# A change to a kernel

A Trainium2 kernel in Tile for eight cores. Each change is traced through the code before it is run; then its result is given, and at the end why.

## The inputs

From the reference program:

~~~python
kernel_name = 'mk_macaron_d1_jaxref_r2_359466'
~~~

The reference program's inputs, by name, type and shape, before any split over the cores:

~~~text
L0_attn_x: bfloat16 [8, 2048, 512]
L0_attn_Wa: bfloat16 [512, 512]
L0_attn_Wx: bfloat16 [512, 512]
L0_attn_ba: bfloat16 [512]
L0_attn_bx: bfloat16 [512]
L0_attn_Lam: bfloat16 [512]
L0_ffn_Wq: bfloat16 [512, 512]
L0_ffn_routers: bfloat16 [255, 512]
L0_ffn_leaf_keys: bfloat16 [256, 512]
L0_ffn_leaf_values: bfloat16 [256, 512]
L0_ffn_Wout_w: bfloat16 [512, 512]
L0_ffn_Wout_b: bfloat16 [512]
~~~

## The kernel

This version passes the check below.

~~~python
import math
from contextlib import ExitStack
import ml_dtypes
import numpy as np
import concourse.bass as bass
import concourse.tile as tile
from concourse import mybir
from concourse.libnrt import (
    PhysicalAddress,
    get_dma_mask_from_physical,
    logical_to_physical_core_id,
)
dt = mybir.dt
A = mybir.AluOpType
F = mybir.ActivationFunctionType
BF, FH, F32, I32 = dt.bfloat16, dt.float16, dt.float32, dt.int32
T = 2048
D = 512
EPS = 1e-5
LN8 = math.log(8.0)
CHUNKS = [256, 512, 512, 512, 256]
SUBS = [[256], [256, 256], [256, 256], [256, 256], [128, 128]]
FAR = 512
LAT = 0.2
def input_shard_spec():
    return {"L0_attn_x": (("core_a", "core_b", "hbm"), None, None)}
def _bitrev(v, bits):
    r = 0
    for _ in range(bits):
        r = (r << 1) | (v & 1)
        v >>= 1
    return r
def _tables():
    pa = np.zeros((128, 128), np.float32)
    pb = np.zeros((128, 128), np.float32)
    for l in range(7):
        for p in range(2**l):
            pa[2**l - 1 + _bitrev(p, l), 2**l + p] = 1.0
    for p in range(128):
        pb[_bitrev(p, 7), p] = 1.0
    p8 = np.zeros((256, 256), np.float32)
    s = 2.0**-9
    for p in range(128):
        left, right = _bitrev(p, 8), _bitrev(p + 128, 8)
        p8[left, p] = s
        p8[right, p] = s
        p8[right, 128 + p] = s
        p8[left, 128 + p] = -s
    ident = np.eye(128, dtype=np.float32)
    tab = np.concatenate([ident, pa, pb, p8[:128], p8[128:]], axis=1)
    return tab.astype(ml_dtypes.bfloat16)
class Buf:
    def __init__(self, pool, tag, shape, dtype, cap, tile_=None):
        self.pool, self.tag, self.shape, self.dtype, self.cap = pool, tag, shape, dtype, cap
        self.t = tile_
        self.users = 0
        self.placed = self.fixed = tile_ is not None
    def __getitem__(self, ix):
        if self.t is None:
            self.t = self.pool.tile(list(self.shape), self.dtype, name=self.tag, tag=self.tag, bufs=self.cap)
        return self.t[ix]
ORDER = (
    "17V 0w 0w 0w 0w 18V 25T 21T 26V 68T 22V 19T 69V 23T 0w 0w 24A 20V 86P 87A 27V 85A 88V 29V 89T 28V 44T 30A 31V "
    "48T 33V 45A 46T 32V 54T 34V 47V 35T 49V 55V 37T 36V 66A 41T 65V 38V 39T 42V 50T 40V 52T 51V 72T 43V 70T 73V "
    "90T 53A 71V 67V 225T 219P 221A 91V 92V 113V 218A 93V 60T 94V 220P 226V 95V 96V 97V 98V 80T 99A 61V 100A 223T "
    "63A 102V 101P 62V 222T 103V 224V 56T 104V 227V 250V 105V 228V 106V 229V 107V 230V 74T 108V 231V 57V 76T 110T "
    "232V 82T 109V 233V 58V 111T 0w 235A 237A 112V 236A 59V 118T 234A 120T 64V 119V 239P 122T 121V 125A 116T 238P "
    "123V 126A 114T 78T 117V 127P 115V 240V 77V 124A 84P 75A 128T 241V 406T 242V 129V 243V 130V 402P 399A 244V 131V "
    "404T 245V 401A 407V 132V 246V 400P 133V 247T 405V 248T 134V 431V 135T 408V 249V 136A 403T 137V 139P 255T 140V "
    "409V 138V 410V 145T 411V 256V 253T 146A 412V 262V 149T 161A 413V 254V 257T 150A 414V 162V 261P 417A 259T 415A "
    "258V 418A 155T 416A 260V 263P 153T 156A 420V 81V 143T 264A 419P 147T 79V 154A 144A 265T 421V 168V 148A 580P "
    "585T 582V 159A 266V 422V 267V 583A 423V 160V 587T 169P 268V 424V 163A 586V 269V 425V 581A 270V 164V 426V 141T "
    "588V 271V 584T 427V 142A 612V 428T 589V 429T 590V 157A 272T 591V 430V 251T 158P 273A 151T 592V 252V 434T 593V "
    "276P 274V 152A 275V 165A 432T 166V 440T 594V 435V 277P 433V 436T 595V 167V 441V 438T 437V 596A 173P 284T 170V "
    "443V 174V 278T 445A 180V 175P 598A 439V 290T 181P 599A 182V 279A 444V 286T 185V 597A 83V 294A 601P 171V 292T "
    "763V 762A 176V 761P 291A 764V 600P 287A 288T 177V 442V 293A 183V 602V 172V 446T 603V 295V 285A 305P 282T 178V "
    "289A 447V 604V 179V 300A 280T 605V 303P 448V 306V 184A 283A 449V 606V 186T 450V 301V 187T 304P 281A 451V 607V "
    "452V 298A 608V 609T 188V 453T 296A 610T 189V 766T 190V 454A 611V 299P 297V 615T 456V 767V 458P 191V 302A 768V "
    "613T 789V 192V 621T 616V 614V 455P 193V 619T 622V 617T 194V 620V 457P 765T 195V 618V 626P 196A 471T 769V 625V "
    "309V 624V 310P 463T 315V 623A 307V 467T 308P 472A 316V 311V 464A 317V 461T 329P 197A 319V 479A 312P 459T 199V "
    "468A 198V 325V 318P 462A 480V 320P 473T 326V 460A 323V 330P 477A 627T 313V 327P 465T 475A 324V 478P 314V 628V "
    "321V 366A 474A 332T 328V 322P 476V 466A 486V 331T 629V 365A 333V 469T 200V 487P 770V 630V 364A 334V 201V 771V "
    "631V 363A 335V 202V 772V 632V 481A 336V 368T 203V 773V 633V 337V 204V 774V 470A 338V 205V 339V 634T 775A 206V "
    "482P 367T 340V 369V 776A 635V 207T 208T 0w 342A 209V 341A 637P 636V 483A 210T 638V 344V 777V 639V 212T 343P "
    "211V 778P 650T 484P 345V 370V 779V 346V 371V 780V 347V 372V 781V 644T 348V 373V 782V 349V 485P 374V 783V 213A "
    "350V 375V 490V 642T 651A 376V 351V 496V 352T 353T 784V 648T 504V 214P 497P 489V 377A 652T 505V 643A 494V 491P "
    "645A 546V 654T 502V 658A 510P 498V 653A 503P 646T 659V 655A 506V 499P 786T 545A 640T 488V 495P 647A 511V 354V "
    "507P 378A 492V 357T 660A 667P 547V 379V 641A 493V 355T 380V 500V 661P 358A 513T 508V 656A 356V 501P 649A 381V "
    "509V 514V 657V 359P 512T 662A 549T 382V 665V 668P 544V 515V 383V 785V 384V 548T 516V 550V 787T 385V 517V 551V "
    "788V 518V 552V 386V 796T 666P 553V 519V 387V 790T 388T 520V 792T 554V 791V 797V 389T 798T 521V 555V 793V 390A "
    "794T 556V 802V 523A 799V 393T 522A 795V 663P 803A 800V 391T 525V 801A 557V 394V 558A 524P 804T 0w 0w 0w 0w "
    "559A 392V 664A 560P 805V 561V 395P 526V 806V 562V 527V 807V 563V 528V 808V 564V 529V 809V 565V 530V 810V 566V "
    "531V 811T 567V 533T 812V 569T 568V 815P 816V 570T 532V 669V 672P 534T 571V 535A 673V 572T 813V 670P 674V 538T "
    "671V 573A 679V 536T 814P 539A 689V 680V 675V 574T 692P 537A 677V 825T 575A 540P 676V 817T 685V 678P 690A 829T "
    "826A 683V 576P 694T 686V 691P 684V 681V 726P 819T 695V 818A 687V 682P 693T 830A 827T 696V 833A 688V 727P 831T "
    "697V 725V 820A 698V 834V 730T 828A 699V 728V 835A 700V 842P 701V 832A 702V 729T 836V 821T 704A 731V 844V 843P "
    "732V 703A 823T 0w 0w 0w 0w 845V 822A 733V 705V 706V 824A 734V 707V 735V 837A 708V 736V 709V 839A 737V 838P "
    "710V 738V 711V 739A 840V 712V 740A 714T 713V 841A 742P 741V 715T 716V 743V 717T 744V 745V 746V 719T 747V 718V "
    "847P 720A 748V 849V 846P 750T 749V 856V 751T 0w 721P 852V 857V 848P 752V 869A 864V 853P 755T 850V 865V 854V "
    "851P 753T 902A 858V 756A 866P 855V 862V 859P 871T 754A 868V 860V 863P 867V 899A 872V 861V 757P 870T 873V 904T "
    "874V 900P 875V 901P 876V 905V 877V 906V 903T 0w 0w 0w 0w 0w 0w 0w 0w 878V 907V 879V 908V 880A 909V 910V 911V "
    "912V 913A 881V 882V 914P 915V 883V 884V 916V 885V 917V 886V 918V 887V 919V 888V 920V 890T 889V 921V 891T 923T "
    "922V 892A 924T 925A 893T 926T 894A 927A 895P 928P "
)
class Plan:
    def __init__(self):
        self.ops = []
        self.stage = "prep"
        self.w, self.r = {}, {}
    def op(self, engs, fn, r=(), w=(), table=None, bias=0.0):
        o = dict(i=len(self.ops), stage=self.stage, engs=engs, fn=fn, table=table, bias=bias, deps=set(), succ=[])
        def norm(items):
            return [(it, None) if isinstance(it, Buf) else it for it in items]
        def over(d, b, part):
            m = d.get(id(b), {})
            return [e for p, e in m.items() if part is None or p is None or p == part]
        r, w = norm(r), norm(w)
        for b, p in r:
            for e in over(self.w, b, p):
                o["deps"].update(e)
        for b, p in w:
            for e in over(self.w, b, p) + over(self.r, b, p):
                o["deps"].update(e)
        for b, p in r:
            self.r.setdefault(id(b), {}).setdefault(p, set()).add(o["i"])
        for b, p in w:
            if p is None:
                self.r[id(b)] = {}
                self.w[id(b)] = {None: {o["i"]}}
            else:
                self.r.get(id(b), {}).pop(p, None)
                self.w.setdefault(id(b), {})[p] = {o["i"]}
        o["deps"].discard(o["i"])
        o["bufs"] = list({id(b): b for b, _ in r + w}.values())
        for b in o["bufs"]:
            b.users += 1
        self.ops.append(o)
        return o
    def ordered(self):
        return [(self.ops[int(w[:-1])], w[-1]) for w in ORDER.split()]
def kernel(tc, ins, outs):
    nc = tc.nc
    eng = {"V": nc.vector, "A": nc.scalar, "P": nc.gpsimd, "T": nc.tensor, "S": nc.sync}
    PE, S = nc.tensor, nc.scalar
    x = ins["L0_attn_x"]
    out = outs[0]
    table = nc.inline_tensor(_tables(), name="own_tables")
    nch = len(CHUNKS)
    starts = [sum(CHUNKS[:k]) for k in range(nch)]
    far = FAR
    recv = nc.dram_tensor("own_recv", [7, far, D], BF)
    pl = Plan()
    op = pl.op
    def v2(n):
        return 0.07 + n * 0.00053
    def v4(n):
        return 0.07 + n * 0.00027
    def v1(n):
        return 0.07 + n * 0.00105
    def ap(n):
        return (n + 61) / 1200.0 + 0.02
    def asb(n):
        return (n + 112) / 1200.0 + 0.02
    def pt2(n):
        return 0.1 + n * 0.002
    def pts(n):
        return 0.2 + n * 0.00083
    def mm_(n, cnt=1):
        return cnt * max(0.027, n / 2000.0)
    with (
        tc.sbuf_pool(name="const", bufs=1) as cp,
        tc.sbuf_pool(name="work", bufs=1) as wp,
        tc.psum_pool(name="ps", bufs=1) as pp,
    ):
        def const(name, shape, d):
            return Buf(cp, name, shape, d, 1, cp.tile(list(shape), d, name=name))
        tab = const("tab", [128, 896], BF)
        identh = const("identh", [128, 128], FH)
        GTc = const("GTc", [128, 4, 256], BF)
        Wa = const("Wa", [128, 4, D], BF)
        Wx = const("Wx", [128, 4, D], BF)
        M = const("M", [128, 2, D], BF)
        Mc = const("Mc", [128, 2, D], BF)
        rm = const("rm", [128, 2], FH)
        onesd = const("onesd", [128, 1], BF)
        krow = const("krow", [1, 128], BF)
        vec = const("vec", [128, 3, 4], BF)
        hba = const("hba", [128, 4], F32)
        hbx = const("hbx", [128, 4], F32)
        cexp = const("cexp", [128, 4], F32)
        quarter = const("quarter", [128, 1], F32)
        ident = tab[:, 0:128]
        njf = (T - far) // 128
        near = [cp.tile([128, njf, D], BF, name="near%d" % r) for r in range(1, 6)]
        warm = pp.tile([128, 512], F32, name="warm", tag="warm", bufs=1)
        def keep_warm():
            PE.matmul(warm[:], lhsT=onesd[:, 0:1].broadcast_to([128, 128]), rhs=onesd[:, 0:1].broadcast_to([128, 512]), start=True, stop=True)
        def big(tag, cap, d=BF):
            return Buf(wp, tag, [128, 4, 512], d, cap)
        def sm(tag, n, cap, d=F32):
            return Buf(wp, tag, [128, n], d, cap)
        def ps(d=F32, n=512):
            return Buf(pp, "ps", [128, n], d, 7)
        xab = [Buf(wp, "xx", None, BF, 2, wp.tile([128, max(njf, 12), 512], BF, name="x%d" % i, tag="xx", bufs=2)) for i in range(2)]
        xs, xoff = [], []
        at_j = [0, 0]
        for k in range(nch):
            i = 0 if at_j[0] + CHUNKS[k] // 128 <= 8 and at_j[1] == 0 else 1
            xs.append(xab[i])
            xoff.append(at_j[i])
            at_j[i] += CHUNKS[k] // 128
        assert max(at_j) <= 12
        Wq = Buf(wp, "tr", None, BF, 2, wp.tile([128, 4, 512], BF, name="Wq", tag="tr", bufs=2))
        rt = Buf(wp, "ti", None, BF, 2, wp.tile([128, 4, 512], BF, name="rt", tag="ti", bufs=2))
        Wo = Buf(wp, "xn", None, BF, 2, wp.tile([128, 4, 512], BF, name="Wo", tag="xn", bufs=2))
        brow = Buf(wp, "y", None, BF, 2, wp.tile([1, D], BF, name="brow", tag="y", bufs=2))
        for b in [Wq, rt, Wo, brow] + xab:
            b.placed = b.fixed = False
        def ld(q, done, buf, part, dst, src):
            eng[q].dma_start(out=dst, in_=src)
            op({"D%d" % len(pl.ops): done + 0.8}, lambda e: None, w=[(buf, part) if part is not None else buf])
        def ldx(q, done, k):
            C, s0 = CHUNKS[k], starts[k]
            ld(q, done, xs[k], "c%d" % k, xs[k][:, xoff[k] : xoff[k] + C // 128, :], x[0, s0 : s0 + C, :].rearrange("(j p) d -> p j d", p=128))
        ld("S", 2.5, rt, "r0", rt[0:127, 0, :], ins["L0_ffn_routers"][0:127, :])
        ld("A", 2.5, tab, None, tab[:, :], table[:, :])
        ld("S", 3.0, rt, "r1", rt[:, 1, :], ins["L0_ffn_routers"][127:255, :])
        ldx("A", 3.5, 0)
        ld("S", 5.0, Wq, None, Wq[:, :, :], ins["L0_ffn_Wq"].rearrange("(b p) d -> p b d", p=128))
        ld("A", 6.0, rt, "lv", rt[:, 2:4, :], ins["L0_ffn_leaf_values"].rearrange("(b p) d -> p b d", p=128))
        ld("S", 7.0, Wo, None, Wo[:, :, :], ins["L0_ffn_Wout_w"].rearrange("(b p) d -> p b d", p=128))
        with nc.allow_non_contiguous_dma("small vectors"):
            for i, nm in enumerate(("L0_attn_ba", "L0_attn_bx", "L0_attn_Lam")):
                ld("P", 9.0, vec, i, vec[:, i, :], ins[nm].rearrange("(b p) -> p b", p=128))
        ld("P", 9.0, brow, None, brow[:, :], ins["L0_ffn_Wout_b"].rearrange("(o d) -> o d", o=1))
        ldx("S", 9.0, 1)
        ld("A", 10.0, Wa, None, Wa[:, :, :], ins["L0_attn_Wa"].rearrange("(b p) d -> p b d", p=128))
        ld("A", 11.5, Wx, None, Wx[:, :, :], ins["L0_attn_Wx"].rearrange("(b p) d -> p b d", p=128))
        for k in range(2, nch):
            ldx("S", 11.5 + 1.5 * (k - 1), k)
        op({"V": 0.3}, lambda e: (e.memset(krow[:, :], 2.0**-8), e.memset(onesd[:, :], 1.0 / D), e.memset(quarter[:, :], 0.25)), w=[krow, onesd, quarter])
        def copy(e, dst, src):
            if e is S:
                e.copy(dst, src)
            else:
                e.tensor_copy(dst, src)
        op({"V": 0.11}, lambda e: e.tensor_copy(identh[:, :], ident), r=[tab], w=[identh])
        wmv = sm("wmv", 4, 1)
        rT = Buf(wp, "t", [128, 4, 256], BF, 3)
        for b in range(4):
            p_ = ps()
            def f(e, b=b, p_=p_):
                e.matmul(p_[:, 0:128], lhsT=rt[0:127, 0, b * 128 : (b + 1) * 128], rhs=tab[0:127, 128:256], start=True, stop=True)
                e.matmul(p_[:, 128:256], lhsT=rt[:, 1, b * 128 : (b + 1) * 128], rhs=tab[:, 256:384], start=True, stop=True)
            op({"T": mm_(128, 4)}, f, r=[(rt, "r0"), (rt, "r1"), tab], w=[p_], bias=50)
            op({"A": ap(256), "V": v1(256)}, lambda e, b=b, p_=p_: copy(e, rT[:, b, :], p_[:, 0:256]), r=[p_], w=[(rT, b)], bias=50)
        junkw = Buf(wp, "B", [128, 512], BF, 2)
        for b in range(4):
            op({"V": 0.3}, lambda e, b=b: e.tensor_scalar(junkw[:, :], Wq[:, b, :], -1.0 / D, 0.0, A.mult, A.add, accum_out=wmv[:, b : b + 1]), r=[(Wq, b)], w=[(wmv, b), junkw], bias=50)
            def g(e, b=b):
                if e is S:
                    e.activation(Wq[:, b, :], Wq[:, b, :], F.Identity, bias=wmv[:, b : b + 1])
                else:
                    e.tensor_scalar(Wq[:, b, :], Wq[:, b, :], wmv[:, b : b + 1], None, A.add)
            op({"V": 0.26, "A": asb(512) + 0.09}, g, r=[(Wq, b), (wmv, b)], w=[(Wq, b)], bias=50)
        for b in range(4):
            p_ = ps()
            def f(e, b=b, p_=p_):
                for q in range(4):
                    e.matmul(p_[:, 0:256], lhsT=Wq[:, q, b * 128 : (b + 1) * 128], rhs=rT[:, q, :], start=(q == 0), stop=(q == 3))
            op({"T": mm_(256, 5)}, f, r=[Wq, rT], w=[p_], bias=50)
            op({"A": ap(256), "V": v1(256)}, lambda e, b=b, p_=p_: copy(e, GTc[:, b, :], p_[:, 0:256]), r=[p_], w=[(GTc, b)], bias=50)
        op({"V": 0.1}, lambda e: e.memset(GTc[:, :, 0:1], 1.0 / D), w=[GTc])
        lvT = Buf(wp, "t", [128, 4, 256], BF, 3)
        for b in range(4):
            p_ = ps()
            def f(e, b=b, p_=p_):
                for h in range(2):
                    e.matmul(p_[:, 0:256], lhsT=rt[:, 2 + h, b * 128 : (b + 1) * 128], rhs=tab[:, 384 + h * 256 : 640 + h * 256], start=(h == 0), stop=(h == 1))
            op({"T": mm_(256, 3)}, f, r=[(rt, "lv"), tab], w=[p_])
            op({"A": ap(256), "V": v1(256)}, lambda e, b=b, p_=p_: copy(e, lvT[:, b, :], p_[:, 0:256]), r=[p_], w=[(lvT, b)])
        WoT = big("s", 2)
        mst = sm("mst", 12, 1)
        mmv = sm("mmv", 4, 1)
        for h in range(2):
            p_ = ps(BF, 1024)
            def f(e, h=h, p_=p_):
                for bb in range(2):
                    for o in range(4):
                        b = 2 * h + bb
                        e.transpose(p_[:, bb * 512 + o * 128 : bb * 512 + (o + 1) * 128], Wo[:, o, b * 128 : (b + 1) * 128], ident)
            op({"T": mm_(128, 8)}, f, r=[Wo, tab], w=[p_])
            op({"V": 0.6, "A": ap(1024)}, lambda e, h=h, p_=p_: copy(e, WoT[:, 2 * h : 2 * h + 2, :], p_[:, :].rearrange("p (b c) -> p b c", b=2)), r=[p_], w=[(WoT, h)])
        for h in range(2):
            p_ = ps()
            def f(e, h=h, p_=p_):
                for b in range(4):
                    e.matmul(p_[:, :], lhsT=lvT[:, b, h * 128 : (h + 1) * 128], rhs=WoT[:, b, :], start=(b == 0), stop=(b == 3 and h == 1))
                if h == 0:
                    e.matmul(p_[:, :], lhsT=krow[:, :], rhs=brow[:, :], start=False, stop=True)
            op({"T": mm_(512, 5)}, f, r=[lvT, WoT, krow, brow], w=[p_])
            def g(e, h=h, p_=p_):
                e.bn_stats(mst[:, 6 * h : 6 * h + 6], p_[:, :])
                e.bn_aggr(mmv[:, 2 * h : 2 * h + 2], mst[:, 6 * h : 6 * h + 6])
            op({"V": 0.75}, g, r=[p_], w=[(mst, h), (mmv, h)])
            op({"V": 0.65}, lambda e, h=h, p_=p_: e.tensor_scalar(Mc[:, h, :], p_[:, :], mmv[:, 2 * h : 2 * h + 1], None, A.subtract), r=[p_, (mmv, h)], w=[(Mc, h)])
            op({"A": ap(512), "V": v1(512)}, lambda e, h=h, p_=p_: copy(e, M[:, h, :], p_[:, :]), r=[p_], w=[(M, h)], bias=-10)
        op({"V": 0.07}, lambda e: e.tensor_copy(rm[:, :], mmv[:, 0:4].rearrange("p (b t) -> p b t", t=2)[:, :, 0]), r=[mmv], w=[rm])
        l1, l2 = sm("l1", 4, 1), sm("l2", 4, 1)
        def f(e):
            e.tensor_scalar(hba[:, :], vec[:, 0, :], 0.5, None, A.mult)
            e.tensor_scalar(hbx[:, :], vec[:, 1, :], 0.5, None, A.mult)
            e.tensor_scalar(l2[:, :], vec[:, 2, :], 0.0, -0.5 * LN8, A.min, A.add)
        op({"V": 0.21}, f, r=[vec], w=[hba, hbx, l2])
        def f(e):
            e.activation(l1[:, :], vec[:, 2, :], F.Abs)
            e.activation(l1[:, :], l1[:, :], F.Exp, scale=-1.0)
            e.activation(l1[:, :], l1[:, :], F.Ln, bias=1.0)
        op({"A": 3.5}, f, r=[vec], w=[l1], bias=-20)
        op({"V": 0.07}, lambda e: e.tensor_tensor(cexp[:, :], l2[:, :], l1[:, :], A.subtract), r=[l1, l2], w=[cexp])
        def rsqrt(v, n, tag, out, scale):
            y = sm(tag + "y", 4, 2)
            a = sm(tag + "a", 4, 2)
            k1 = math.sqrt(3.0 * scale / 8.0)
            c = {"V": 0.08}
            op(c, lambda e: e.tensor_scalar(y[:, :n].bitcast(I32), v[:, :n].bitcast(I32), -0.5, float(0x5F3759DF), A.mult, A.add), r=[v], w=[y])
            op(c, lambda e: e.scalar_tensor_tensor(a[:, :n], y[:, :n], k1, v[:, :n], A.mult, A.mult), r=[y, v], w=[a])
            op(c, lambda e: e.tensor_tensor(a[:, :n], a[:, :n], y[:, :n], A.mult), r=[a, y], w=[a])
            op(c, lambda e: e.scalar_tensor_tensor(a[:, :n], a[:, :n], -10.0 * scale / 8.0 / k1, a[:, :n], A.add, A.mult), r=[a], w=[a])
            op(c, lambda e: e.scalar_tensor_tensor(out[:, 0, :n] if len(out.shape) == 3 else out[:, :n], a[:, :n], 15.0 * scale / 8.0, y[:, :n], A.add, A.mult), r=[a, y], w=[(out, 0)])
        def squares(C, src, off, parts):
            nj = C // 128
            small = C <= 256
            sq = Buf(wp, "sqs" if small else "sq", [128, 4, 256 if small else 512], BF, 2)
            def fn(e, b):
                a = src[:, b, off : off + C]
                if e is S:
                    e.activation(sq[:, b, :C], a, F.Square)
                else:
                    e.tensor_tensor(sq[:, b, :C], a, a, A.mult)
            for b in range(4):
                op({"P": pt2(C), "A": asb(C), "V": v2(C)}, lambda e, b=b: fn(e, b), r=[(src, q) for q in parts(b)], w=[(sq, b)])
            s2 = ps()
            def g(e):
                for j in range(nj):
                    for b in range(4):
                        e.matmul(s2[:, j : j + 1], lhsT=sq[:, b, j * 128 : (j + 1) * 128], rhs=onesd[:, :], start=(b == 0), stop=(b == 3))
            op({"T": 0.027 * 4 * nj}, g, r=[sq, onesd], w=[(s2, "sq")])
            return s2
        def stage_xT(k):
            nj = CHUNKS[k] // 128
            xt = xs[k]
            xT = big("xT", 2)
            for h in range((nj + 1) // 2):
                w = min(2, nj - h * 2)
                p_ = ps(BF, 1024)
                def f(e, h=h, w=w, p_=p_):
                    for jj in range(w):
                        for b in range(4):
                            e.transpose(p_[:, b * 256 + jj * 128 : b * 256 + (jj + 1) * 128], xt[:, xoff[k] + 2 * h + jj, b * 128 : (b + 1) * 128], ident)
                op({"T": mm_(128, 4 * w)}, f, r=[(xt, "c%d" % k), tab], w=[p_])
                def g(e, h=h, w=w, p_=p_):
                    copy(e, xT[:, :, h * 256 : h * 256 + w * 128], p_[:, :].rearrange("p (b c) -> p b c", b=4)[:, :, : w * 128])
                op({"V": 0.07 + w * 0.27, "A": ap(512 * w)}, g, r=[p_], w=[(xT, h)])
            return xT
        def variance(ms, m, nj, tag):
            v = sm(tag, 4, 2)
            op({"V": 0.08}, lambda e: e.scalar_tensor_tensor(v[:, :nj], m[:, :nj], -1.0, m[:, :nj], A.mult, A.mult), r=[m], w=[v])
            op({"V": 0.08}, lambda e: e.scalar_tensor_tensor(v[:, :nj], ms[:, :nj], EPS, v[:, :nj], A.add, A.add), r=[(ms, "sq"), v], w=[v])
            return v
        def gate(C, xT, off, parts, sqparts, tag):
            nj = C // 128
            s2 = squares(C, xT, off, sqparts)
            zs = []
            m3 = sm("m" + tag, 4, 2)
            for h in range((nj + 1) // 2):
                z = ps()
                zs.append(z)
                w = min(2, nj - 2 * h)
                def f(e, h=h, w=w, z=z):
                    for jj in range(w):
                        j = 2 * h + jj
                        for b in range(4):
                            e.matmul(z[:, jj * 256 : (jj + 1) * 256], lhsT=xT[:, b, off + j * 128 : off + (j + 1) * 128], rhs=GTc[:, b, :], start=(b == 0), stop=(b == 3))
                op({"T": mm_(256, 4 * w)}, f, r=[(xT, q) for q in parts(h)] + [GTc], w=[z])
                op({"V": 0.08}, lambda e, h=h, w=w, z=z: e.tensor_copy(m3[:, 2 * h : 2 * h + w], z[:, :].rearrange("p (j n) -> p j n", j=2)[:, :w, 0]), r=[z], w=[(m3, h)])
            v = variance(s2, m3, nj, "v" + tag)
            hr = sm("hr" + tag, 4, 3)
            rsqrt(v, nj, "r" + tag, hr, 0.5)
            return zs, hr, m3
        def tree(C, zs, hr):
            nj = C // 128
            t = Buf(wp, "t", [128, 4, 256], FH, 3)
            f_ = Buf(wp, "f", [128, 4, 2, 128], FH, 2)
            U = Buf(wp, "U", [128, 4, 256], FH, 2)
            ua = Buf(wp, "ua", [128, 4, 64], FH, 2)
            ub = Buf(wp, "ub", [128, 4, 64], FH, 2)
            for j in range(nj):
                op({"A": ap(256) + 0.09}, lambda e, j=j: e.activation(t[:, j, :], zs[j // 2][:, (j % 2) * 256 : (j % 2 + 1) * 256], F.Tanh, scale=hr[:, j : j + 1]), r=[zs[j // 2], hr], w=[(t, j)], table="gen")
            for i, sg in ((0, -1.0), (1, 1.0)):
                op({"P": pts(nj * 128), "V": v4(nj * 128)}, lambda e, i=i, sg=sg: e.tensor_scalar(f_[:, :nj, i, :], t[:, :nj, 0:128], sg, 1.0, A.mult, A.add), r=[t], w=[(f_, i)])
            cur = f_
            for l in range(1, 7):
                n = 2**l
                dst = U if l == 6 else (ua if l % 2 else ub)
                def g(e, n=n, dst=dst, cur=cur):
                    c = f_[:, :nj, :, 1] if cur is f_ else cur[:, :nj, 0:n]
                    e.tensor_tensor(
                        dst[:, :nj, 0 : 2 * n].rearrange("p j (s n) -> p j s n", s=2),
                        c.unsqueeze(2).broadcast_to([128, nj, 2, n]),
                        f_[:, :nj, :, n : 2 * n],
                        A.mult,
                    )
                op({"V": v2(nj * 2 * n)}, g, r=[cur if cur is f_ else (cur, "a"), f_], w=[(dst, "a")])
                cur = dst
            op({"V": v2(nj * 128)}, lambda e: e.tensor_tensor(U[:, :nj, 128:256], U[:, :nj, 0:128], t[:, :nj, 128:256], A.mult), r=[(U, "a"), t], w=[(U, "b")])
            UT = Buf(wp, "UT", [128, 2, 512], FH, 2)
            p_ = ps(FH, 1024)
            for h in range(2):
                def g(e, h=h):
                    for j in range(nj):
                        e.transpose(p_[:, h * 512 + j * 128 : h * 512 + (j + 1) * 128], U[:, j, h * 128 : (h + 1) * 128], identh[:, :])
                op({"T": mm_(128, nj)}, g, r=[(U, "ab"[h]), identh], w=[(p_, h)])
            op({"A": ap(2 * C), "V": 0.07 + 2 * C * 0.00053}, lambda e: copy(e, UT[:, :, :C], p_[:, :].rearrange("p (h c) -> p h c", h=2)[:, :, :C]), r=[p_], w=[UT])
            return UT
        def stage_ffn1(k, xT):
            C = CHUNKS[k]
            nj = C // 128
            zs, hr, m = gate(C, xT, 0, lambda h: [h], lambda b: [None], "1")
            UT = tree(C, zs, hr)
            nm = sm("nm", 4, 3, BF)
            op({"V": 0.08}, lambda e: e.tensor_scalar(nm[:, :nj], m[:, :nj], -1.0, None, A.mult), r=[m], w=[nm])
            st = ps()
            def f(e):
                for j in range(nj):
                    for h in range(2):
                        e.matmul(st[:, j : j + 1], lhsT=UT[:, h, j * 128 : (j + 1) * 128], rhs=rm[:, h : h + 1], start=(h == 0), stop=(h == 1))
            op({"T": 0.027 * 2 * nj}, f, r=[UT, rm], w=[st], bias=-15)
            mean1 = sm("mean1", 4, 4)
            op({"V": 0.08}, lambda e: e.tensor_tensor(mean1[:, :nj], st[:, :nj], nm[:, :nj], A.subtract), r=[st, nm], w=[mean1], bias=-15)
            x1T = big("x1T", 4)
            for b in range(4):
                p_ = ps()
                def f(e, b=b, p_=p_):
                    for h in range(2):
                        e.matmul(p_[:, :C], lhsT=Mc[:, h, b * 128 : (b + 1) * 128], rhs=UT[:, h, :C], start=(h == 0), stop=False)
                    for j in range(nj):
                        e.matmul(p_[:, j * 128 : (j + 1) * 128], lhsT=nm[:, j : j + 1].broadcast_to([128, 128]), rhs=ident, start=False, stop=(j == nj - 1))
                op({"T": mm_(C, 3)}, f, r=[Mc, UT, nm, tab], w=[p_])
                op({"V": v1(C)}, lambda e, b=b, p_=p_: e.tensor_tensor(x1T[:, b, :C], p_[:, :C], xT[:, b, :C], A.add), r=[p_, xT], w=[(x1T, (b, q)) for q in range(len(SUBS[k]))])
            s2 = squares(C, x1T, 0, lambda b: [(b, q) for q in range(len(SUBS[k]))])
            v = sm("v2", 4, 2)
            op({"V": 0.08}, lambda e: e.tensor_scalar(v[:, :nj], s2[:, :nj], 1.0, EPS, A.mult, A.add), r=[(s2, "sq")], w=[v])
            rb = Buf(wp, "rb", [128, 4], BF, 2)
            rsqrt(v, nj, "r2", rb, 1.0)
            bc = ps()
            def f(e):
                for j in range(nj):
                    e.matmul(bc[:, j * 128 : (j + 1) * 128], lhsT=rb[:, j : j + 1].broadcast_to([128, 128]), rhs=ident, start=True, stop=True)
            op({"T": mm_(128, nj)}, f, r=[rb, tab], w=[bc])
            B = Buf(wp, "B", [128, 512], BF, 2)
            op({"A": ap(C), "V": v1(C)}, lambda e: copy(e, B[:, :C], bc[:, :C]), r=[bc], w=[B])
            xn = big("xn", 2, FH)
            for h in range(4):
                op({"V": v2(C), "P": pt2(C)}, lambda e, h=h: e.tensor_tensor(xn[:, h, :C], x1T[:, h, :C], B[:, :C], A.mult), r=[(x1T, (h, q)) for q in range(len(SUBS[k]))] + [B], w=[(xn, h)])
            return dict(x1T=x1T, xn=xn, mean1=mean1)
        ys = []
        def stage_lru(k, f1):
            C = CHUNKS[k]
            xn, x1T = f1["xn"], f1["x1T"]
            tr, ti = big("tr", 2, FH), big("ti", 2, FH)
            at = tr
            s = big("s", 2, FH)
            yt = big("y", 2, FH)
            x2T = x1T
            for W, hb_, dst in ((Wa, hba, tr), (Wx, hbx, ti)):
                for m in range(4):
                    p_ = ps()
                    def f(e, m=m, p_=p_, W=W):
                        for b in range(4):
                            e.matmul(p_[:, :C], lhsT=W[:, b, m * 128 : (m + 1) * 128], rhs=xn[:, b, :C], start=(b == 0), stop=(b == 3))
                    op({"T": mm_(C, 4)}, f, r=[W, xn], w=[p_])
                    op({"A": ap(C) + 0.09}, lambda e, m=m, p_=p_, hb_=hb_, dst=dst: e.activation(dst[:, m, :C], p_[:, :C], F.Tanh, bias=hb_[:, m : m + 1], scale=0.5), r=[p_, hb_], w=[(dst, m)], table="gen")
            for m in range(4):
                op({"A": asb(C) + 0.09}, lambda e, m=m: e.activation(at[:, m, :C], tr[:, m, :C], F.Exp, bias=cexp[:, m : m + 1], scale=-0.5 * LN8), r=[(tr, m), cexp], w=[(at, m)], table="gen")
                op({"P": pt2(C), "V": v2(C)}, lambda e, m=m: e.tensor_tensor(s[:, m, :C], at[:, m, :C], at[:, m, :C], A.mult), r=[(at, m)], w=[(s, m)])
            op({"A": asb(4 * C) + 0.09}, lambda e: e.activation(s[:, :, :C], s[:, :, :C], F.Sqrt, bias=quarter[:, :], scale=-0.25), r=[s, quarter], w=[s], table="sqrt")
            for h in range(2):
                hs = slice(2 * h, 2 * h + 2)
                op({"P": pts(2 * C), "V": v4(2 * C)}, lambda e, hs=hs: e.tensor_scalar(ti[:, hs, :C], ti[:, hs, :C], 1.0, 1.0, A.mult, A.add), r=[(ti, 2 * h), (ti, 2 * h + 1)], w=[(ti, 2 * h), (ti, 2 * h + 1)])
                op({"V": v2(2 * C), "P": pt2(2 * C)}, lambda e, hs=hs: e.tensor_tensor(ti[:, hs, :C], ti[:, hs, :C], xn[:, hs, :C], A.mult), r=[(ti, 2 * h), (ti, 2 * h + 1), xn], w=[(ti, 2 * h), (ti, 2 * h + 1)])
            for m in range(4):
                op({"V": v2(C), "P": pt2(C)}, lambda e, m=m: e.tensor_tensor(s[:, m, :C], s[:, m, :C], ti[:, m, :C], A.mult), r=[(s, m), (ti, m)], w=[(s, m)])
            off = 0
            for si, c in enumerate(SUBS[k]):
                for m in range(4):
                    def f(e, m=m, off=off, c=c):
                        if off:
                            init = yt[:, m, off - 1 : off]
                        elif k:
                            init = ys[k - 1][:, m, CHUNKS[k - 1] - 1 : CHUNKS[k - 1]]
                        else:
                            init = 0.0
                        e.tensor_tensor_scan(yt[:, m, off : off + c], at[:, m, off : off + c], s[:, m, off : off + c], init, A.mult, A.add)
                    prev = [(yt, (m, si - 1))] if si else ([(ys[k - 1], (m, len(SUBS[k - 1]) - 1))] if k else [])
                    op({"V": 0.07 + c * 0.0021}, f, r=[(at, m), (s, m)] + prev, w=[(yt, (m, si))])
                    op({"V": v2(c), "P": pt2(c)}, lambda e, m=m, off=off, c=c: e.tensor_tensor(x2T[:, m, off : off + c], x1T[:, m, off : off + c], yt[:, m, off : off + c], A.add), r=[(yt, (m, si))], w=[(x2T, (m, si))])
                off += c
            ys.append(yt)
            return x2T
        def stage_ffn2(k, si, off, f1, x2T):
            C = SUBS[k][si]
            nj = C // 128
            mine = [(x2T, (b, si)) for b in range(4)]
            j0 = off // 128
            mean1 = f1["mean1"]
            zs, hr, _ = gate(C, x2T, off, lambda h: [(b, si) for b in range(4)], lambda b: [(b, si)], "3")
            UT = tree(C, zs, hr)
            o = Buf(wp, "o", [128, max(map(max, SUBS)) // 128, 512], BF, 4)
            for j in range(nj):
                p_ = ps()
                def f(e, j=j, p_=p_):
                    for h in range(2):
                        e.matmul(p_[:, :], lhsT=UT[:, h, j * 128 : (j + 1) * 128], rhs=M[:, h, :], start=(h == 0), stop=False)
                    for b in range(4):
                        e.matmul(p_[:, b * 128 : (b + 1) * 128], lhsT=x2T[:, b, off + j * 128 : off + (j + 1) * 128], rhs=ident, start=False, stop=(b == 3))
                op({"T": mm_(512, 3)}, f, r=[UT, M, tab] + mine, w=[p_])
                def g(e, j=j, p_=p_):
                    if e is S:
                        e.activation(o[:, j, :], p_[:, :], F.Identity, bias=mean1[:, j0 + j : j0 + j + 1])
                    else:
                        e.tensor_scalar(o[:, j, :], p_[:, :], mean1[:, j0 + j : j0 + j + 1], None, A.add)
                op({"A": ap(512) + 0.09, "V": v1(512) + 0.06}, g, r=[p_, mean1], w=[(o, j)])
            return o
        stack = ExitStack()
        link = {}
        opened = Buf(None, "opened", None, None, 9, 0)
        def open_link(e):
            for i in range(2):
                near.append(wp.tile([128, max(njf, 12), D], BF, name="near%d" % (6 + i), tag="xx", bufs=2))
            link["cc"] = stack.enter_context(
                tc.collective(
                    replica_groups=[list(range(8))],
                    shared_outs=[recv[:, :, :]] + [t[:] for t in near],
                    sems=sum(len(z) for z in SUBS),
                    entry_for_body_only=False,
                )
            )
        if True:
            outq = Buf(None, "outq", None, None, 9, 0)
            def send(k, s0, C, o):
                nj = C // 128
                def f(e):
                    cc = link["cc"]
                    for arm in tc.SwitchCoreId([mybir.EngineType.Pool, mybir.EngineType.SP], n=128):
                        rank = arm.logical % 8
                        base = arm.logical - rank
                        me = int(arm)
                        if rank == 0:
                            if k == 0:
                                cc.wait_entry_barrier(synchronizes=[])
                            inc = 0
                            for r in range(1, 8):
                                src = logical_to_physical_core_id(base + r)
                                inc += bin(get_dma_mask_from_physical(src, me)).count("1")
                            if s0 < far:
                                acquire = [recv[:, s0 : s0 + C, :]]
                            else:
                                jj = (s0 - far) // 128
                                acquire = [t[:, jj : jj + nj, :] for t in near]
                            cc.wait_inc(cc.sems[k], inc, acquire=acquire)
                            nc.sync.dma_start(
                                out=out[0, s0 : s0 + C, :].rearrange("(j p) d -> p j d", p=128),
                                in_=o[:, :nj, :],
                            )
                            if s0 < far:
                                nc.sync.dma_start(out=out[1:8, s0 : s0 + C, :], in_=recv[:, s0 : s0 + C, :])
                            else:
                                for r in range(7):
                                    nc.sync.dma_start(
                                        out=out[r + 1, s0 : s0 + C, :].rearrange("(j p) d -> p j d", p=128),
                                        in_=near[r][:, jj : jj + nj, :],
                                    )
                        else:
                            dst = logical_to_physical_core_id(base)
                            pa = PhysicalAddress.from_phys(dst, node_id=arm.pa.node_id)
                            if s0 < far:
                                there = recv[rank - 1, s0 : s0 + C, :].rearrange("(j p) d -> p j d", p=128)
                            else:
                                there = near[rank - 1][:, (s0 - far) // 128 : (s0 - far) // 128 + nj, :]
                            cc.remote_dma(
                                there,
                                o[:, :nj, :],
                                remote_sem=cc.sems[k],
                                pid=pa.pnc,
                                routing_id=pa.rid,
                                dma_engine_mask=get_dma_mask_from_physical(me, dst),
                            )
                b = Buf(None, "sent%d" % k, None, None, 9, 0)
                op({"P": 0.5}, f, r=[o, opened], w=[b], bias=30)
                b2 = Buf(None, "arrived%d" % k, None, None, 9, 0)
                op({"snd": 2.2}, lambda e: None, r=[b], w=[b])
                op({"L%d" % k: 3.4 + 3.0 * C / 512}, lambda e: None, r=[b], w=[b2])
                op({"out": (16.2 if s0 < far else 11.8) * C / 512}, lambda e: None, r=[b2], w=[outq])
            ns = 0
            xTs = []
            for k in range(nch):
                pl.stage = "ln1.%d" % k
                xTs.append(stage_xT(k))
            pl.stage = "open"
            op({"P": 0.5}, open_link, w=[xab[0], xab[1], opened])
            for k in range(nch):
                xT = xTs[k]
                pl.stage = "ffn1.%d" % k
                f1 = stage_ffn1(k, xT)
                pl.stage = "lru.%d" % k
                x2T = stage_lru(k, f1)
                off = 0
                for si, c in enumerate(SUBS[k]):
                    pl.stage = "ffn2.%d.%d" % (k, si)
                    send(ns, starts[k] + off, c, stage_ffn2(k, si, off, f1, x2T))
                    off += c
                    ns += 1
            with tc.manual_schedule():
                for o, e in pl.ordered():
                    if e == "w":
                        keep_warm()
                    else:
                        o["fn"](eng[e])
                stack.close()
~~~

## The check

Each version is built for the chip and then run in the instruction-level simulator with its race detector on. The run must end, and the outputs must be finite and agree with the reference within bounds. A version can fail by a data race, a semaphore race, a deadlock, NaN or inf, wrong values, a read of memory that it has not written, or a refusal by the build. The simulator fills memory that was never written with NaN and refuses most reads of bytes that still belong to an earlier tile. Tile gives a tile its slot at its first write; tiles of one tag take their slots in the order in which the code first writes them, while other ready work may be reordered; a deadlock over slots is found when the kernel is built.

## Change 1, to the kernel above

~~~diff
--- before.py
+++ after.py
@@ -60,47 +60,49 @@
             self.t = self.pool.tile(list(self.shape), self.dtype, name=self.tag, tag=self.tag, bufs=self.cap)
         return self.t[ix]
 ORDER = (
-    "17V 0w 0w 0w 0w 18V 25T 21T 26V 68T 22V 19T 69V 23T 0w 0w 24A 20V 86P 87A 27V 85A 88V 29V 89T 28V 44T 30A 31V "
-    "48T 33V 45A 46T 32V 54T 34V 47V 35T 49V 55V 37T 36V 66A 41T 65V 38V 39T 42V 50T 40V 52T 51V 72T 43V 70T 73V "
-    "90T 53A 71V 67V 225T 219P 221A 91V 92V 113V 218A 93V 60T 94V 220P 226V 95V 96V 97V 98V 80T 99A 61V 100A 223T "
-    "63A 102V 101P 62V 222T 103V 224V 56T 104V 227V 250V 105V 228V 106V 229V 107V 230V 74T 108V 231V 57V 76T 110T "
-    "232V 82T 109V 233V 58V 111T 0w 235A 237A 112V 236A 59V 118T 234A 120T 64V 119V 239P 122T 121V 125A 116T 238P "
-    "123V 126A 114T 78T 117V 127P 115V 240V 77V 124A 84P 75A 128T 241V 406T 242V 129V 243V 130V 402P 399A 244V 131V "
-    "404T 245V 401A 407V 132V 246V 400P 133V 247T 405V 248T 134V 431V 135T 408V 249V 136A 403T 137V 139P 255T 140V "
-    "409V 138V 410V 145T 411V 256V 253T 146A 412V 262V 149T 161A 413V 254V 257T 150A 414V 162V 261P 417A 259T 415A "
-    "258V 418A 155T 416A 260V 263P 153T 156A 420V 81V 143T 264A 419P 147T 79V 154A 144A 265T 421V 168V 148A 580P "
-    "585T 582V 159A 266V 422V 267V 583A 423V 160V 587T 169P 268V 424V 163A 586V 269V 425V 581A 270V 164V 426V 141T "
-    "588V 271V 584T 427V 142A 612V 428T 589V 429T 590V 157A 272T 591V 430V 251T 158P 273A 151T 592V 252V 434T 593V "
-    "276P 274V 152A 275V 165A 432T 166V 440T 594V 435V 277P 433V 436T 595V 167V 441V 438T 437V 596A 173P 284T 170V "
-    "443V 174V 278T 445A 180V 175P 598A 439V 290T 181P 599A 182V 279A 444V 286T 185V 597A 83V 294A 601P 171V 292T "
-    "763V 762A 176V 761P 291A 764V 600P 287A 288T 177V 442V 293A 183V 602V 172V 446T 603V 295V 285A 305P 282T 178V "
-    "289A 447V 604V 179V 300A 280T 605V 303P 448V 306V 184A 283A 449V 606V 186T 450V 301V 187T 304P 281A 451V 607V "
-    "452V 298A 608V 609T 188V 453T 296A 610T 189V 766T 190V 454A 611V 299P 297V 615T 456V 767V 458P 191V 302A 768V "
-    "613T 789V 192V 621T 616V 614V 455P 193V 619T 622V 617T 194V 620V 457P 765T 195V 618V 626P 196A 471T 769V 625V "
-    "309V 624V 310P 463T 315V 623A 307V 467T 308P 472A 316V 311V 464A 317V 461T 329P 197A 319V 479A 312P 459T 199V "
-    "468A 198V 325V 318P 462A 480V 320P 473T 326V 460A 323V 330P 477A 627T 313V 327P 465T 475A 324V 478P 314V 628V "
-    "321V 366A 474A 332T 328V 322P 476V 466A 486V 331T 629V 365A 333V 469T 200V 487P 770V 630V 364A 334V 201V 771V "
-    "631V 363A 335V 202V 772V 632V 481A 336V 368T 203V 773V 633V 337V 204V 774V 470A 338V 205V 339V 634T 775A 206V "
-    "482P 367T 340V 369V 776A 635V 207T 208T 0w 342A 209V 341A 637P 636V 483A 210T 638V 344V 777V 639V 212T 343P "
-    "211V 778P 650T 484P 345V 370V 779V 346V 371V 780V 347V 372V 781V 644T 348V 373V 782V 349V 485P 374V 783V 213A "
-    "350V 375V 490V 642T 651A 376V 351V 496V 352T 353T 784V 648T 504V 214P 497P 489V 377A 652T 505V 643A 494V 491P "
-    "645A 546V 654T 502V 658A 510P 498V 653A 503P 646T 659V 655A 506V 499P 786T 545A 640T 488V 495P 647A 511V 354V "
-    "507P 378A 492V 357T 660A 667P 547V 379V 641A 493V 355T 380V 500V 661P 358A 513T 508V 656A 356V 501P 649A 381V "
-    "509V 514V 657V 359P 512T 662A 549T 382V 665V 668P 544V 515V 383V 785V 384V 548T 516V 550V 787T 385V 517V 551V "
-    "788V 518V 552V 386V 796T 666P 553V 519V 387V 790T 388T 520V 792T 554V 791V 797V 389T 798T 521V 555V 793V 390A "
-    "794T 556V 802V 523A 799V 393T 522A 795V 663P 803A 800V 391T 525V 801A 557V 394V 558A 524P 804T 0w 0w 0w 0w "
-    "559A 392V 664A 560P 805V 561V 395P 526V 806V 562V 527V 807V 563V 528V 808V 564V 529V 809V 565V 530V 810V 566V "
-    "531V 811T 567V 533T 812V 569T 568V 815P 816V 570T 532V 669V 672P 534T 571V 535A 673V 572T 813V 670P 674V 538T "
-    "671V 573A 679V 536T 814P 539A 689V 680V 675V 574T 692P 537A 677V 825T 575A 540P 676V 817T 685V 678P 690A 829T "
-    "826A 683V 576P 694T 686V 691P 684V 681V 726P 819T 695V 818A 687V 682P 693T 830A 827T 696V 833A 688V 727P 831T "
-    "697V 725V 820A 698V 834V 730T 828A 699V 728V 835A 700V 842P 701V 832A 702V 729T 836V 821T 704A 731V 844V 843P "
-    "732V 703A 823T 0w 0w 0w 0w 845V 822A 733V 705V 706V 824A 734V 707V 735V 837A 708V 736V 709V 839A 737V 838P "
-    "710V 738V 711V 739A 840V 712V 740A 714T 713V 841A 742P 741V 715T 716V 743V 717T 744V 745V 746V 719T 747V 718V "
-    "847P 720A 748V 849V 846P 750T 749V 856V 751T 0w 721P 852V 857V 848P 752V 869A 864V 853P 755T 850V 865V 854V "
-    "851P 753T 902A 858V 756A 866P 855V 862V 859P 871T 754A 868V 860V 863P 867V 899A 872V 861V 757P 870T 873V 904T "
-    "874V 900P 875V 901P 876V 905V 877V 906V 903T 0w 0w 0w 0w 0w 0w 0w 0w 878V 907V 879V 908V 880A 909V 910V 911V "
-    "912V 913A 881V 882V 914P 915V 883V 884V 916V 885V 917V 886V 918V 887V 919V 888V 920V 890T 889V 921V 891T 923T "
-    "922V 892A 924T 925A 893T 926T 894A 927A 895P 928P "
+    "17V 0w 0w 0w 0w 0w 0w 0w 0w 0w 0w 0w 0w 0w 0w 0w 0w 0w 0w 0w 0w 18V 25T 23T 26V 68T 24V 21T 69V 19T 0w 0w 0w "
+    "0w 0w 0w 22A 20V 86A 87P 85V 88V 27V 89T 50T 29V 28A 48T 31V 51A 46T 30A 33V 54T 32V 47A 34V 44T 49A 55V 35T "
+    "45V 39T 36V 66A 65V 37T 40V 41T 38V 52T 42V 70T 43V 72T 71V 90T 53A 67V 223T 73A 91V 92V 113V 93V 56T 94V 224V "
+    "219P 218A 95V 96V 220A 97V 98V 225T 221A 57V 99A 100A 222T 58V 59A 82T 102P 226V 101V 80T 250V 227V 103V 228V "
+    "60T 104V 229V 105V 230V 106V 231V 107V 232V 108V 78T 233V 63A 61V 110T 0w 0w 0w 237A 109V 234A 64V 62V 111T "
+    "236A 112A 74T 235A 120T 238P 116T 121V 122T 117V 239P 126A 118T 123V 124A 114T 119V 127P 76T 115V 240V 75V "
+    "125A 84P 77A 128T 241V 404T 242V 129V 243V 130V 400A 402P 244V 131V 406T 245V 399A 405V 132V 246V 401A 133V "
+    "247T 407V 248T 134V 408V 403T 431V 249A 409V 410V 135T 411V 136A 253T 412V 140P 139V 413V 257T 414V 254V 137P "
+    "416A 417A 138P 258V 259T 418A 415A 261V 153T 263P 260V 155T 154A 420V 264V 255T 419P 156A 149T 168V 256V 169P "
+    "143T 150A 421V 81V 145T 79A 141T 422V 423V 262A 587T 582V 583P 146A 580V 424V 581A 265T 425V 588V 161A 585T "
+    "426V 142A 266V 162V 144A 267V 427V 584T 157A 268V 586V 147T 269V 159A 589V 612V 158V 590V 251T 270V 160P 148A "
+    "428T 591V 271V 252V 429T 592V 272T 163A 593V 430V 151T 273A 164V 152A 438T 594V 276V 277P 165A 595V 166V 440T "
+    "275V 439V 167P 434T 274V 444V 290T 441V 596A 172P 171V 170V 284T 173V 445P 174V 178V 278T 291A 175V 598A 179V "
+    "182P 176V 599A 286T 279A 184V 180V 285A 292T 177V 287A 181P 435V 432T 183A 436T 185P 442V 293A 433V 294A 288T "
+    "305P 437V 597A 300A 443V 186T 295P 282T 601V 83V 289A 301V 446T 600P 763A 762V 283A 766T 764V 447V 761P 306V "
+    "298A 303P 448V 602V 280T 449V 767V 603V 450V 789V 768V 604V 451V 299P 605V 765T 452V 281A 187T 606V 769V 607V "
+    "296A 304P 770V 453T 608V 609T 188V 771V 454A 610T 0w 0w 0w 0w 0w 297V 772V 189V 611V 302A 773V 190V 456V 621T "
+    "455P 774V 191V 192V 617T 193V 622V 458P 613T 194V 618V 619T 457P 195V 626V 775A 615T 620V 310V 624P 471T 625V "
+    "616V 196A 776A 309P 463T 317V 472A 614V 308V 623A 473T 778P 325V 464A 777P 313V 307P 197A 627T 318V 474A 465T "
+    "321V 330A 198P 199V 315V 479A 322P 461T 311V 466A 314P 323V 364A 459T 326P 462A 312V 486P 319V 328A 467T 477A "
+    "324V 320V 480P 316V 460A 327V 368T 779V 200V 366V 365A 780V 201V 628V 329A 781V 478P 202V 629V 481A 332T 782V "
+    "203V 630V 369V 783V 631V 468A 370V 204V 632V 482V 487P 331T 475A 469T 205V 633V 333V 784V 334V 363A 206V 476V "
+    "207T 208T 785V 470A 634T 335V 209V 786T 787T 367T 483A 635V 484P 212T 788V 638V 210T 637P 371V 639V 372V 796T "
+    "336V 636V 790T 373V 794T 337V 485P 797V 338V 374V 795V 654T 213A 802V 339V 375V 490V 801A 340V 648T 376V 211A "
+    "496V 491P 342A 489V 650T 504V 497P 494V 646T 214P 498V 341A 510P 651A 495V 640T 343V 344V 649A 499P 506V 655A "
+    "488P 345V 642T 509V 346V 665V 641A 347V 505V 348V 652T 511V 666P 378A 349V 492V 643A 791V 656A 644T 350V 493V "
+    "351V 658A 500V 353T 352T 508P 653A 657V 513T 659V 501P 377A 354V 647A 667V 512T 507P 357T 514V 380V 546A 379V "
+    "515V 668P 544V 662A 547V 355T 381V 516V 358V 645A 798T 382V 356A 517V 792T 0w 0w 0w 0w 0w 0w 502V 660A 518V "
+    "359P 383V 799V 519V 663P 503V 384V 520V 793V 549T 385V 521V 800V 545P 522A 386V 661V 523A 388T 387V 664A 550V "
+    "548T 803V 524P 389T 551V 525V 804T 390V 526V 805V 552V 391T 527V 806V 553V 528V 807V 554V 529V 808V 393T 0w 0w "
+    "0w 555V 530V 809V 556V 392V 531V 394A 557V 810V 669V 671P 533T 811T 532V 558A 673V 534T 0w 0w 0w 0w 0w 0w 0w "
+    "0w 0w 0w 0w 0w 0w 395P 812V 674V 672P 814V 813V 559A 815V 681V 535A 689P 561V 679V 536T 816P 682V 680V 538T "
+    "725A 560V 670V 692P 537A 562V 677V 821T 539A 829T 675V 678P 822A 827T 685V 830A 540P 817T 837A 683V 676P 831T "
+    "828A 686V 818A 838P 819T 563V 691V 727A 564V 687V 694T 684P 690A 820A 565V 688V 833A 566V 693T 728A 695V 730T "
+    "567V 696V 835A 834V 568V 726A 697V 836V 832A 570T 698V 569T 731V 729T 699V 571V 825T 700V 844V 823T 732V 701V "
+    "826A 845V 572T 702V 824A 733V 842P 734V 703A 574T 0w 0w 0w 0w 0w 0w 0w 0w 0w 0w 0w 0w 0w 0w 0w 735V 704A 573V "
+    "843P 839A 706V 575A 705V 736V 840V 707V 737V 841A 708V 576P 738V 709V 710V 711V 712V 714T 713V 715T 0w 0w 739A "
+    "716V 849P 847V 719T 852V 848P 856V 717T 0w 0w 0w 0w 0w 0w 0w 0w 0w 0w 0w 0w 0w 853P 860V 740A 846P 857V 854V "
+    "867A 720V 718A 742P 855P 850V 741P 864V 721P 858V 743V 851V 865P 859V 744V 871T 866A 862V 869P 899A 745V 861P "
+    "902A 863V 746V 868P 872V 901A 900V 904T 747V 873V 748V 903T 870T 905V 749V 750T 874V 906V 751T 0w 0w 875V 907V "
+    "752V 908V 876V 753T 909V 877V 910V 878V 911V 879V 755T 0w 0w 0w 0w 0w 0w 0w 0w 0w 0w 0w 0w 0w 912V 754V 880A "
+    "913A 881V 756A 882V 914P 915V 883V 884V 916V 757P 885V 917V 886V 918V 887V 919V 888V 920V 890T 889V 921V 891T "
+    "923T 922V 892A 924T 925A 893T 926T 894V 927A 895P 928P "
 )
 class Plan:
     def __init__(self):
@@ -192,9 +194,11 @@
         ident = tab[:, 0:128]
         njf = (T - far) // 128
         near = [cp.tile([128, njf, D], BF, name="near%d" % r) for r in range(1, 6)]
-        warm = pp.tile([128, 512], F32, name="warm", tag="warm", bufs=1)
+        def stat():
+            return Buf(pp, "st", [128, 16], F32, 8)
+        warm = pp.tile([128, 256], F32, name="warm", tag="warm", bufs=1)
         def keep_warm():
-            PE.matmul(warm[:], lhsT=onesd[:, 0:1].broadcast_to([128, 128]), rhs=onesd[:, 0:1].broadcast_to([128, 512]), start=True, stop=True)
+            PE.matmul(warm[:], lhsT=onesd[:, 0:1].broadcast_to([128, 128]), rhs=onesd[:, 0:1].broadcast_to([128, 256]), start=True, stop=True)
         def big(tag, cap, d=BF):
             return Buf(wp, tag, [128, 4, 512], d, cap)
         def sm(tag, n, cap, d=F32):
@@ -340,7 +344,7 @@
                     e.tensor_tensor(sq[:, b, :C], a, a, A.mult)
             for b in range(4):
                 op({"P": pt2(C), "A": asb(C), "V": v2(C)}, lambda e, b=b: fn(e, b), r=[(src, q) for q in parts(b)], w=[(sq, b)])
-            s2 = ps()
+            s2 = stat()
             def g(e):
                 for j in range(nj):
                     for b in range(4):
@@ -430,7 +434,7 @@
             UT = tree(C, zs, hr)
             nm = sm("nm", 4, 3, BF)
             op({"V": 0.08}, lambda e: e.tensor_scalar(nm[:, :nj], m[:, :nj], -1.0, None, A.mult), r=[m], w=[nm])
-            st = ps()
+            st = stat()
             def f(e):
                 for j in range(nj):
                     for h in range(2):
~~~

### Trace

1. The hunks, in order.
   - `ORDER` is replaced. The same op numbers appear to be re-sequenced, some engine letters move (`86P`→`86A`, `87A`→`87P`, `894A`→`894V`), and there are more `0w` warm matmuls.
   - `stat()` is new: pool `pp` (PSUM), tag `st`, shape [128, 16] F32, cap 8.
   - `warm` shrinks from [128, 512] to [128, 256] F32, tag `warm`, bufs 1. The `rhs` of `keep_warm` shrinks to 256 columns with it.
   - In `squares`, `s2` comes from `stat()` instead of `ps()`.
   - In `stage_ffn1`, `st` comes from `stat()` instead of `ps()`.

2. Op numbering, needed to read `ORDER`. The loads are ops 0 to 16, the memset of `krow`, `onesd` and `quarter` is 17, and `identh` is 18. The rT pairs are 19 to 26, wmv/Wq 27 to 34, GTc 35 to 42 and 43, lvT 44 to 51, WoT 52 to 55, and M 56 to 63. The transposes of x are 68 to 83 and `open_link` is 84. For ffn1.0 the squares are 85 to 88, `s2` is 89, z is 90, m3 is 91, variance is 92 and 93, and `st` is 114 with its reader 115. No `op(...)` call is added or removed, so the numbers stay valid.

3. Does the new order break a data dependence at its start? `17V` still precedes every `0w`, so `onesd` is written before `keep_warm` reads it. `18V 25T 23T 26V 68T 24V 21T 69V 19T ... 22A 20V` keeps each rT matmul ahead of its copy. `86A 87P 85V 88V ... 89T` puts all four squares ahead of the matmul that reads `sq`, and `69V` precedes them. `50T ... 51A`, `48T ... 49A`, `46T ... 47A`, `44T ... 45V` all precede `56T`, as do `53A` and `55V`. The first stretch is in order.

4. A middle trip and the tail. For ffn1.1 the squares are 218 to 221, `s2` is 222, the z matmuls are 223 and 225, and variance ends at 228. The new text gives `219P 218A ... 220A ... 225T 221A ... 222T ... 227V ... 228V`, so producers lead readers. At the end, `890T 889V 921V 891T ... 892A ... 893T ... 894V ... 895P` puts matmul 893 ahead of its evacuation on V. Op 894 is the bias add with cost entries `"A"` and `"V"`, and its function has a `tensor_scalar` branch for V. That is legal, because V may read PSUM.

5. Engine changes elsewhere: `87P` is a square of `xT`, which reads SBUF and writes SBUF, so GpSimd does not touch PSUM. `86A` takes the `F.Square` branch. No new P op with a PSUM operand shows in the stretches traced.

6. Shapes of the new statistics tile. `s2` is used as `s2[:, j : j + 1]` with j up to 3, and is read as `ms[:, :nj]` or `s2[:, :nj]`. `st` is used the same way. Sixteen columns hold four. Each matmul writes one fp32 column, so no index leaves the tile. `keep_warm` writes `warm[:]`, 256 columns, from a 256-column broadcast; the shapes match.

7. PSUM space. PSUM has 16 KiB per partition, 8 banks of 2 KiB. Before the change, `ps` holds 7 slots: [128, 512] F32 is 2048 bytes, and [128, 1024] BF or FH is 2048 bytes. `warm` was 2048 bytes. The total was 7 + 1 = 8 banks, exactly full. After the change `ps()` still says `Buf(pp, "ps", [128, n], d, 7)`, so it keeps 7 banks. `warm` needs 256 × 4 = 1024 bytes and `st` needs 8 × 16 × 4 = 512 bytes.

8. Question: do `warm` and `st` share the last bank? By raw bytes the sum is 14336 + 1024 + 512 = 15872 of 16384, which would fit. The shrink of `warm` to half a bank saves PSUM space only under that count. However, Tile pads each PSUM tile to one bank, and two live tiles never share a bank. With that padding `warm` is still one full bank and each `st` slot is one full bank. The demand is 7 + 8 + 1 = 16 banks, 32 KiB, against 8 banks. Even one `st` slot would make 9. Nothing printed gives `pp` a different padding: it is `tc.psum_pool(name="ps", bufs=1)`, and `Buf.__getitem__` calls `self.pool.tile(..., bufs=self.cap)` with cap 8. The allocation does not fit, and the build has to refuse it.

9. What would follow if the slots were packed by bytes after all? `st` slots and `warm` would share one bank. The Trainium skill's PSUM page says that a matmul which starts a group clears the written bits of the whole bank over the quadrants it writes, without clearing data. Each `g` in `squares` issues the four matmuls of column j together before column j + 1, and `f` for `st` issues its two together. `keep_warm` runs only between ops of the manual order. So finished columns keep their data and no open group is cut, and the values would survive.

10. In that packed layout, the collision between engines remains. Op 93V reads `s2` while a `0w` or another `s2` matmul may write the same bank and quadrants. The same PSUM page says that two engines on one bank and quadrant at once raise an error, even at disjoint columns. Tile serialises same-bank accesses within a tensor; across tiles it relies on disjoint banks. That would be a possible bank conflict, but it comes only if the build gets through.

11. Slots and waits otherwise. `ps` now has fewer users, so pressure on its 7 slots falls. The `st` tiles are written by 89T, 114T, 128T and so on, and each is read by a V op that does not wait on a later `st`. No cycle appears in the stretches traced. The sends keep their order `214P`, `359P`, `395P`, `540P`, `576P`, and later P ops follow, so the `cc.sems` use is unchanged.

12. Weighing. The reordering and the shapes close where traced. The certain fault on the stated allocation rule is PSUM space: 16 banks asked of 8, met at build before any run. A bank conflict between `warm` and `st` ranks second and needs packing that the rule denies. The forecast is a refusal by the build for lack of PSUM space.

Verdict before the run: the build refuses it (chance of passing: 22 in 100).

### Result

The version was refused by the build.

~~~text
ValueError: Not enough space for pool "ps" with 32 kb per partition, max_allocated=0 in MemoryType.PSUM. There was 8 banks left
Pool allocated at kernel.py:218
~~~

## Trying a fix

Step 8 found it: pool "ps" asks 32 kb per partition, 16 banks (7 `ps`, 8 `st`, 1 `warm`), and the message leaves 8. `stat()` set it off. The repair tried here puts statistics and `warm` in one bank, leaving `ps` its seven.

~~~diff
--- before.py
+++ after.py
@@ -196,8 +196,11 @@
         near = [cp.tile([128, njf, D], BF, name="near%d" % r) for r in range(1, 6)]
         def stat():
-            return Buf(pp, "st", [128, 16], F32, 8)
-        warm = pp.tile([128, 256], F32, name="warm", tag="warm", bufs=1)
+            c = 256 + 8 * len(stats)
+            stats.append(Buf(pp, "st", [128, 8], F32, 1, warm[:, c : c + 8]))
+            return stats[-1]
+        stats = []
+        warm = pp.tile([128, 512], F32, name="warm", tag="warm", bufs=1)
         def keep_warm():
-            PE.matmul(warm[:], lhsT=onesd[:, 0:1].broadcast_to([128, 128]), rhs=onesd[:, 0:1].broadcast_to([128, 256]), start=True, stop=True)
+            PE.matmul(warm[:, 0:256], lhsT=onesd[:, 0:1].broadcast_to([128, 128]), rhs=onesd[:, 0:1].broadcast_to([128, 256]), start=True, stop=True)
         def big(tag, cap, d=BF):
             return Buf(wp, tag, [128, 4, 512], d, cap)
~~~

Seven `ps` slots and one `warm` bank make 8. The 24 statistics take 192 of the 256 columns beside the warm ones, so none is reused. Each accumulation group is issued whole, so a later start clears no bits it still needs, and Tile serialises two engines on one tile's bank. The remaining risk is a fault that the refusal hid, above all a wait for a `ps` or SBUF slot under the new `ORDER`. Chance of passing: 80 in 100.

The patched version passed the check.

The run confirms that the pool fits and that the new `ORDER` passes with seven `ps` slots; the patched version was not run on a chip. The patch cures the fault. It gives up overlap between TensorE writes and VectorE reads in the shared bank, and the [128, 16] shape becomes [128, 8]. Change 1 asked for eight slots reused in turn, while the patch gives each of the 24 statistics its own columns; no run tested eight column ranges reused in turn, so that variant is not ruled out.

## Why change 1 failed

The rule that decides it is Tile's padding of every PSUM tile to a whole bank: a slot of 16 × 4 = 64 bytes costs 2 KiB, so small shapes save nothing. Before the change, seven `ps` slots and `warm` filled the 8 banks exactly, and the statistics drew on those seven slots instead of a tag of their own.

On a chip. The build refuses this version, so no program exists and nothing reaches a chip.

The trace in hindsight. Step 8 decided it, and the message's total agrees with its padded count.

The result settles the question of step 8: slots are not packed by bytes. Steps 9 and 10 therefore describe a layout that the failing version never reached. The patched version does put the statistics and the warm matmuls in one bank, but as slices of one tile, where Tile serialises same-bank accesses of two engines, which answers the conflict of step 10. Step 9's reasoning on finished columns applies there. Steps 3 to 5 and 11 sampled stretches of `ORDER` rather than all of it. The refusal tested none of it; the patched version ran the whole of it and passed.

To carry over. When a change adds a PSUM tag or shrinks a PSUM tile in a full pool, count `bufs` times whole banks for every tag against 8, because small shapes save nothing; slices of one tile are what share a bank.
